# A change to a kernel

A Trainium2 kernel in raw Bass. Each change is traced through the code before it is run; then its result is given, and at the end why.

## The inputs

From the reference program:

~~~python
kernel_name = 'mk_seq_preln_d1_jaxref_r8_34bab7'
~~~

The reference program's inputs, by name, type and shape:

~~~text
L0_attn_x: float32 [2, 2048, 128]
L0_attn_in_W: float32 [128, 128]
L0_attn_in_b: float32 [128]
L0_attn_log_dt: float32 [128]
L0_attn_C: float32 [128, 32, 2]
L0_attn_log_A_real: float32 [128, 32]
L0_attn_A_imag: float32 [128, 32]
L0_attn_D_skip: float32 [128]
L0_attn_glu_W: float32 [256, 128]
L0_attn_glu_b: float32 [256]
L0_attn_out_W: float32 [128, 128]
L0_attn_out_b: float32 [128]
L0_ffn_router_w: float32 [128, 14]
L0_ffn_rms_w: float32 [14, 128]
L0_ffn_w1: float32 [14, 128, 256]
L0_ffn_w2: float32 [14, 256, 128]
L0_ffn_rms_w_s: float32 [2, 128]
L0_ffn_w1_s: float32 [2, 128, 256]
L0_ffn_w2_s: float32 [2, 256, 128]
~~~

## The kernel

This version passes the check below. Parts that the changes do not touch are left out, as marked.

~~~python
from contextlib import ExitStack
import numpy as np
import concourse.bass as bass
from concourse import mybir
F32 = mybir.dt.float32
U32 = mybir.dt.uint32
ALU = mybir.AluOpType
ACT = mybir.ActivationFunctionType
AX = mybir.AxisListType
P = 128
LN_EPS = 1e-5
RMS_EPS = 1.1920929e-07
PI = float(np.pi)
MAGIC = 12582912.0
LOG2E = float(np.log2(np.e))
LN2_HI = 0.693359375
LN2_LO = float(np.log(2.0) - 0.693359375)
TWO_PI = 6.2831850
FACT = [1.0, 1.0, 2.0, 6.0, 24.0, 120.0, 720.0, 5040.0, 40320.0, 362880.0]
def build_kernel(nc, x, in_w, in_b, log_dt, c_par, log_a, a_imag, d_skip, glu_w, glu_b,
                 out_w, out_b, router_w, rms_w, w1, w2, rms_ws, w1s, w2s, out):
    B, L, D = x.shape
    N = a_imag.shape[1]
    NT = B * L // P
    NC = L // P
    NPAIR = D // 2
    NG, HG = 4, D // 4
    PG = HG // 2
    NX = D // 4
    E, ES, HID = w1.shape[0], w1s.shape[0], w1.shape[2]
    EA, HC = E + ES, HID // P
    TOKENS = B * L
    ROUTES = 2 * TOKENS
    STEP = 6
    NBLK = -(-(ROUTES // P + E - 1) // STEP) * STEP
    UNROLL = 2 * STEP
    LOOPS = (NBLK - STEP) // UNROLL
    LOADS = NBLK - STEP + UNROLL
    RB = TOKENS // P + 1
    NULL = E * RB
    NROW = (NULL + 1) * P
    ROW = D + 2
    NOWHERE = 1 << 20
    CH = NT // 4
    TILES = 4
    RSQRT_SEED = float(0x5F1FFFF9)
    SH_FIRST = 18
    SH_TAIL = SH_FIRST + LOOPS
    WOVEN = 8
    SP_PADS = E - 4
    IN_BANKS, OUT_BANKS = (2, 0, 6), (3, 4, 5)
    HALF = NC // 2
    assert NT - SH_TAIL == 2 * TILES
    assert (NBLK - STEP) % UNROLL == 0 and (B, L, D, N) == (2, 2048, 128, 32) and (E, ES, HID) == (14, 2, 256)
    ctx = ExitStack()
    with ctx:
        def sb(name, shape, dt=F32):
            return ctx.enter_context(nc.sbuf_tensor(name, shape, dt))
        def sem(name):
            return ctx.enter_context(nc.semaphore(name))
        bank = [ctx.enter_context(nc.psum_tensor(f"bank{i}", [P, 512], F32)) for i in range(8)]
        x_sb = sb("x_sb", [P, NT, D])
        xn = sb("xn", [P, NT, D])
        xnT = sb("xnT", [P, 2, 512])
        u = sb("u", [P, D, NT])
        v1 = sb("v1", [P, D, 2, N])
        v2 = sb("v2", [P, NPAIR, P])
        area = sb("area", [P, 13312])
        v2_flat = v2[:].rearrange("p q s -> p (q s)")
        xn_flat = xn[:].rearrange("p i d -> p (i d)")
        abb = [a_.rearrange("p (h c) -> p h c", h=HG) for a_ in
               (area[:, 0:2048], area[:, 2048:4096], xn_flat[:, 0:2048], xn_flat[:, 2048:4096])]
        mag = area[:, 4096:8192].rearrange("p (g m) -> p g m", g=NG)
        trig = [t_.rearrange("p (r m) -> p r m", r=2) for t_ in
                (area[:, 8192:10240], area[:, 10240:12288], area[:, 0:2048], area[:, 2048:4096])]
        rnd = area[:, 12288:13312]
        s_bd = sb("s_bd", [P, NPAIR, 2, NT])
        st = sb("st", [P, 2, NX, NT])
        v1_flat = v1[:].rearrange("p h r n -> p (h r n)")
        hank = [h_.rearrange("p (h t) -> p h t", h=HG)
                for h_ in (area[:, 8192:12288], xn_flat, area[:, 0:4096], area[:, 4096:8192])]
        yq = area[:, 0:4096]
        y_sb = xn
        w1_sb = v1_flat[:, 4096:8192].rearrange("p (e m) -> p e m", e=EA)
        w2_sb = v1_flat[:, 0:4096].rearrange("p (e c d) -> p e c d", e=EA, c=HC)
        h0T = v2_flat[:, 0:4096]
        yT = v2_flat[:, 4096:5120].rearrange("p (z m) -> p z m", z=2)
        aT = v2_flat[:, 5120:6144].rearrange("p (z m) -> p z m", z=2)
        sg = v2_flat[:, 6144:7168].rearrange("p (z m) -> p z m", z=2)
        ga = v2_flat[:, 7168:8192].rearrange("p (z m) -> p z m", z=2)
        hx = area[:, 0:NT * 2 * ROW].rearrange("p (i k c) -> p i k c", i=NT, k=2)
        u_flat = u[:].rearrange("p h c -> p (h c)")
        lg, lgm, gt = [u_flat[:, 64 * i:64 * i + TILES * E].rearrange("p (i e) -> p i e", e=E) for i in range(3)]
        oh, sel = [u_flat[:, 192 + 128 * i:192 + 128 * i + 2 * TILES * E].rearrange("p (k i e) -> p k i e", k=2, e=E)
                   for i in range(2)]
        seen, upto, first = [u_flat[:, 448 + 128 * i:448 + 128 * i + (TILES + 1) * E].rearrange("p (e i) -> p e i", e=E)
                             for i in range(3)]
        best = u_flat[:, 896:896 + 8 * TILES].rearrange("p (i n) -> p i n", i=TILES)
        which = u_flat[:, 960:960 + 8 * TILES].bitcast(U32).rearrange("p (i n) -> p i n", i=TILES)
        x2T = u_flat[:, 2048:3072].rearrange("p (z m) -> p z m", z=2)
        w2h = u_flat[:, 3584:4096].rearrange("p (e d) -> p e d", e=ES * HC)
        ended = u_flat[:, 1024:1024 + E]
        cols = u_flat[:, 1056:1058]
        xs = area[:, NT * 2 * ROW:NT * 2 * ROW + UNROLL * ROW].rearrange("p (z c) -> p z c", z=UNROLL)
        xsT = xn_flat[:, 0:768].rearrange("p (z c) -> p z c", z=3)
        act_sb = xn_flat[:, 768:2304].rearrange("p (z c) -> p z c", z=3)
# ... lines 107 to 109 left out
        wc = v2_flat[:, 5120:8192].rearrange("p (z w c) -> p z w c", z=STEP, w=2)
        yl = area[:, 0:8192].rearrange("p (k i d) -> p k i d", k=2, i=NT)
        ident = sb("ident", [P, P])
        exch = sb("exch", [P, P])
# ... lines 114 to 149 left out
        ksb = xnT[:].rearrange("p z m -> p (z m)").rearrange("p (g m) -> p g m", g=NG)
        stats = sb("stats", [P, NT, 6])
        mv = sb("mv", [P, NT, 2])
        ve = sb("ve", [P, NT])
        wsum = sb("wsum", [P, 1])
        rstdr = sb("rstdr", [P, NT])
        shift = sb("shift", [P, CH, 4])
        glubh = sb("glubh", [P, 1])
        rs0 = sb("rs0", [P, NT])
        rs1 = sb("rs1", [P, NT])
        rstd = sb("rstd", [P, NT])
        nmr = sb("nmr", [P, NT])
        rs2 = sb("rs2", [P, NT])
        rs1p = sb("rs1p", [P, NT])
        cbig_flat = cbig[:].rearrange("p q m -> p (q m)")
        upper, ones = cbig_flat[:, 0:P], cbig_flat[:, P:2 * P]
# ... lines 166 to 183 left out
        xs_dram = nc.dram_tensor("xs_dram", [NROW, ROW], F32, kind="Internal")
        y_dram = nc.dram_tensor("y_dram", [ROUTES, D], F32, kind="Internal")
        ab_dram = nc.dram_tensor("ab_dram", [D, 2 * N], F32, kind="Internal")
        kp_dram = nc.dram_tensor("kp_dram", [NG * P, 256], F32, kind="Internal")
# ... lines 188 to 260 left out
        ga_ready = sem("ga_ready")
        h0_ready = sem("h0_ready")
        ids_ready = sem("ids_ready")
        hx_ready = sem("hx_ready")
        hT_ps = sem("hT_ps")
        hT_ready = sem("hT_ready")
        r_ps = sem("r_ps")
        rwm_ps = sem("rwm_ps")
        rwc_ready = sem("rwc_ready")
        x2T_ps = sem("x2T_ps")
        x2T_ready = sem("x2T_ready")
        w2h_ready = sem("w2h_ready")
        tanh_ready = sem("tanh_ready")
        gated = sem("gated")
        ptab_ready = sem("ptab_ready")
        cols_ready = sem("cols_ready")
        rows_ps = sem("rows_ps")
        count_ps = sem("count_ps")
        iota_ready = sem("iota_ready")
        lg_ready = sem("lg_ready")
        ex_ready = sem("ex_ready")
        m_ready = sem("m_ready")
        rank_ps = sem("rank_ps")
        rank_used = sem("rank_used")
        pos_ready = sem("pos_ready")
        sh_ps = sem("sh_ps")
        sh_ready = sem("sh_ready")
        so_ps = sem("so_ps")
        so_added = sem("so_added")
        rows_out = sem("rows_out")
        xs_in = [sem(f"xs_in{z}") for z in range(UNROLL)]
        pool_turn = sem("pool_turn")
        xt_ps = sem("xt_ps")
        xt_ready = sem("xt_ready")
        wc_ready = sem("wc_ready")
        hid_ps = sem("hid_ps")
        act_ready = sem("act_ready")
        yb_ps = sem("yb_ps")
        yb_ready = sem("yb_ready")
        yb_out = [sem(f"yb_out{z}") for z in range(STEP)]
        low_in = [sem(f"low_in{c}") for c in range(CH // 2)]
        high_in = [sem(f"high_in{c}") for c in range(CH)]
        sum_ready = sem("sum_ready")
        out_done = sem("out_done")
        def in_bank(u_):
            if WOVEN <= u_ < SH_FIRST:
                return IN_BANKS[(u_ - WOVEN) % 3]
            return {WOVEN - 3: 2, WOVEN - 1: 3}.get(u_, 6)
        def out_bank(u_):
            return OUT_BANKS[(u_ - WOVEN) // 4] if u_ >= WOVEN else 5 if u_ >= WOVEN - 3 else 7
        def tail_in(u_):
            return u_ % 2
        def tail_out(u_):
            return 6 + (u_ - SH_TAIL) // TILES
        def out_at(u_):
            return P * ((u_ - WOVEN) % 4) if u_ >= WOVEN else P * (u_ - (WOVEN - 3)) if u_ >= WOVEN - 3 else P + P * (u_ % 2)
        x_tok = x.rearrange("b (c p) d -> p (b c) d", p=P)
        y_tok = y_dram.ap().rearrange("(k p i) d -> p k i d", p=P, k=2)
        def table_product(engine, g, r):
            return engine.tensor_tensor(v1[:, g * HG:(g + 1) * HG, r], mag[:, g].rearrange("p (h n) -> p h n", h=HG),
                                        trig[g][:, r].rearrange("p (h n) -> p h n", h=HG), ALU.mult)
        def state_copy(k, r, lo, hi):
            m, e = k // 2, k % 2
            dst = s_bd[64 * e + 32 * r:64 * e + 32 * r + 32, m::2, e, :].rearrange("p x (b c) -> p x b c", b=B)
            src = st[32 * k:32 * k + 32, r].rearrange("p x (b c) -> p x b c", b=B)
            return dst[:, :, :, lo + 1:hi + 1], src[:, :, :, lo:hi]
        def y_tiles(i):
            return y_sb[:, :, 16 * i:16 * i + 16].rearrange("p c (x k) -> p c x k", k=4)
        block = ctx.enter_context(nc.Block())
        @block.sync
        def _(sp):
            sp.dma_start(p33[:, 0:1], log_dt.rearrange("(h o) -> h o", o=1)).then_inc(par_in, 16)
            sp.dma_start(p33[:, 1:N + 1], log_a).then_inc(par_in, 16)
            sp.dma_start(aim[:], a_imag).then_inc(par_in, 16)
            sp.dma_start(cpar[:], c_par).then_inc(par_in, 16)
            def load_x(g):
                sp.dma_start(x_sb[:, 8 * g:8 * g + 8, :], x_tok[:, 8 * g:8 * g + 8, :]).then_inc(x_in[g], 16)
            for g in range(4):
                load_x(g)
            sp.wait_ge(ab_ready, 1)
            sp.dma_start(ab_dram.ap(), ab[:].rearrange("p a n -> p (a n)")).then_inc(ab_out, 16)
            sp.wait_ge(ab_out, 16)
            for g in range(NG):
                src = bass.AP(ab_dram, g * HG * 2 * N, [[0, P], [1, HG * 2 * N]])
                sp.dma_start(abb[g].rearrange("p h c -> p (h c)"), src).then_inc(abb_in[g], 16)
            sp.wait_ge(dskip_zero, 1)
            for b in range(4):
                sp.dma_start(dskip[32 * b:32 * b + 8, :], d_skip.rearrange("(g b r) -> b r g", g=NG, b=4)[b],
                             allow_slow_non_contiguous=True).then_inc(dskip_in, 16)
            for g in range(NG):
                if g == 0:
                    sp.wait_ge(v1_dve, 4)
                elif g == 1:
                    sp.wait_ge(mag_ready, NG)
                    sp.wait_ge(abb_used, NG)
                else:
                    sp.wait_ge(v1_dve, 2 * NG)
                sp.wait_ge(kp_out[g], 16)
                for b in range(4):
                    src = bass.AP(kp_dram, (g * P + 32 * b) * 256, [[1, P], [256, 8], [1, P]])
                    sp.dma_start(hank[g][:, 8 * b:8 * b + 8, :], src).then_inc(hank_in[g], 16)
            sp.wait_ge(xinit_ready, 1)
            sp.dma_start(xs_dram.ap()[NULL * P:NROW, :], xinit[:]).then_inc(pads_out, 16)
            sp.wait_ge(b_ps, NG)
            sp.wait_ge(v2_ps, 16)
            sp.dma_start(w1_sb[:, 0:E], w1.rearrange("e p m -> p e m")).then_inc(ew_in, 16)
            sp.dma_start(w1_sb[:, E:EA], w1s.rearrange("e p m -> p e m")).then_inc(ew_in, 16)
# ... lines 368 to 379 left out
            def block_places(first, n):
                _, places = nc.values_load_multi_w_load_instructions(
                    btab[0:1, bass.ds(first, n)], engines=[mybir.EngineType.SP], min_val=0, max_val=NULL)
                return places
            def load_rows(first, z0, n=4):
                load_blocks(block_places(first, n), z0)
            def load_blocks(places, z0):
                for z, r in enumerate(places, z0):
                    sp.dma_start(xs[:, z, :], xs_rows[:, bass.ds(r, 1), :]
                                 .rearrange("p b c -> p (b c)")).then_inc(xs_in[z], 16)
            first_places = [block_places(z, 4) for z in range(0, UNROLL, 4)]
            sp.wait_ge(rows_out, 16 * 2 * NT)
            for z, places in enumerate(first_places):
                load_blocks(places, 4 * z)
            def written(k, least):
                _, counts = nc.values_load_multi_w_load_instructions(
                    ltab[0:1, k], engines=[mybir.EngineType.SP], min_val=32 * (least // UNROLL), max_val=32 * (LOOPS + 1))
                return counts
            sp.wait_ge(ltab_ready, 1)
            low, high = written(0, TOKENS // P), written(1, ROUTES // P)
# ... lines 400 to 421 left out
            for c in range(CH):
                rows = slice(4 * c, 4 * c + 4)
                sp.wait_ge(sum_ready, c + 1)
                sp.dma_start(out_tok[:, rows], x_sb[:, rows]).then_inc(out_done, 16)
            for z in range(UNROLL):
                sp.wait_ge(xs_in[z], 16 * (LOOPS + (z < STEP + 4)))
# ... lines 428 to 431 left out
        def _(pool):
            g_ = nc.gpsimd
            steps = [0]
            def link(ins):
                steps[0] += 1
                ins.then_inc(pool_step, 1)
                pool.wait_ge(pool_step, steps[0])
# ... lines 439 to 454 left out
            pool.wait_ge(ab_ready, 1)
            link(ts(ey[:], ab[:, 0, :], -24.0, 1.0 / 32, ALU.max, ALU.mult))
            link(ts(em[:], ey[:], 1.0 / FACT[9], None, ALU.mult))
            for k in (8, 7, 6, 5, 4, 3, 2, 1):
# ... lines 459 to 514 left out
            for g in range(4):
                rows = slice(8 * g, 8 * g + 8)
                g_.tensor_tensor(x_sb[:, rows], x_sb[:, rows], outb_bc[:].unsqueeze(1).broadcast_to([P, 8, D]),
                                 ALU.add).then_inc(r0_ready, 1)
            pool.wait_ge(yq_ps, 8)
            ids = hx[:, :, :, D:D + 1].bitcast(U32).rearrange("p i k o -> p i (k o)")
            g_.iota(ids, pattern=[[1, NT], [0, 2]], base=0, channel_multiplier=NT).then_inc(ids_ready, 1)
            pool.wait_ge(t0_ps, NG)
            g_.iota(seen[:, :, 0], pattern=[[RB, E]], base=0, channel_multiplier=0, allow_small_or_imprecise_dtypes=True)
# ... lines 524 to 539 left out
            def send_block(z):
                pool.indirect_dma_start(out=y_dram.ap(), out_offset=bass.IndirectOffsetOnAxis(ap=ybi[:, z:z + 1].bitcast(U32), axis=0),
                                        in_=yb[:, z, :], in_offset=None, bounds_check=last_row,
                                        oob_is_err=False).then_inc(yb_out[z // 2], 16)
# ... lines 544 to 552 left out
        def _(dve):
            v = nc.vector
            steps = [0]
            def link(ins):
                steps[0] += 1
                ins.then_inc(dve_step, 1)
                dve.wait_ge(dve_step, steps[0])
# ... lines 560 to 564 left out
            dve.wait_ge(par_in, 64)
            link(v.tensor_scalar(p33[:], p33[:], -87.0, 88.0, ALU.max, ALU.min))
            link(v.tensor_scalar(z33[:], p33[:], LOG2E, MAGIC + 127.0, ALU.mult, ALU.add))
            link(v.tensor_scalar(q33[:], z33[:], -(MAGIC + 127.0), None, ALU.add))
# ... lines 569 to 589 left out
            def ln_stats(g):
                dve.wait_ge(x_in[g], 16)
                for i in range(8 * g, 8 * g + 8):
                    last = v.bn_stats(stats[:, i, :], x_sb[:, i, :])
                link(last)
            def ln_scale():
# ... lines 596 to 630 left out
            def evict_u(i):
                dve.wait_ge(u_ps, i + 1)
                for c in range(4):
                    last = v.scalar_tensor_tensor(out=u[:, :, 4 * i + c], in0=bank[(i + 2) % 8][:, P * c:P * c + P],
                                                  scalar=rstdr[:, 4 * i + c:4 * i + c + 1], in1=inb_bc[:],
                                                  op0=ALU.mult, op1=ALU.add)
                last.then_inc(u_ready, 1)
            def products(g):
                dve.wait_ge(mag_ready, g + 1)
                dve.wait_ge(trig_ready, g + 1)
                table_product(v, g, 0).then_inc(v1_dve, 1)
                table_product(v, g, 1).then_inc(v1_dve, 1)
# ... lines 643 to 670 left out
            def weigh_states(g):
                dve.wait_ge(b_ps, g + 1)
                x_ = slice(8 * g, 8 * g + 8)
                shape = [P, 2, 8, NT]
                own = bank[g][:].rearrange("p (r x c) -> p r x c", r=2, x=8)
                cross = rnd[:, 512 * (g % 2):512 * (g % 2) + 512].rearrange("p (r x c) -> p r x c", r=2, x=8)
                v.tensor_tensor(st[:, :, x_], lw[:, 1:3, x_].unsqueeze(3).broadcast_to(shape), own, ALU.mult)
                link(v.tensor_tensor(cross, lw[:, 5, x_].unsqueeze(1).unsqueeze(3).broadcast_to(shape), own[:, ::-1], ALU.mult))
                v.tensor_tensor(st[:, :, x_], st[:, :, x_], cross, ALU.add).then_inc(st_dve, 1)
# ... lines 680 to 701 left out
            last.then_inc(sbd_dve, 1)
            for i in range(25, NT):
                last = v.tensor_scalar(x_sb[:, i, :], x_sb[:, i, :], rs1p[:, i:i + 1], nmr[:, i:i + 1], ALU.mult, ALU.add)
            last.then_inc(x0_ready, 1)
            for i in range(1, 8, 2):
                dve.wait_ge(yq_ps, i + 1)
                v.tensor_copy(y_tiles(i), bank[i][:].rearrange("p (x k c) -> p c x k", x=4, k=4)).then_inc(y_dve, 1)
            def glu(c):
                dve.wait_ge(ga_ready, c + 1)
                dve.wait_ge(sg_ready, c + 1)
                if c >= 2:
                    dve.wait_ge(o_ps, c - 1)
                v.scalar_tensor_tensor(out=aT[:, c % 2], in0=sg[:, c % 2], scalar=1.0, in1=ga[:, c % 2],
                                       op0=ALU.add, op1=ALU.mult).then_inc(aT_ready, 1)
            def over_experts(a):
                return a.unsqueeze(2).broadcast_to([P, TILES, E])
            after, nb, cnb, wgt = [x_[:] for x_ in e14]
            def gate_shared(u_):
                dve.wait_ge(tanh_ready, u_ + 1)
                z = half[u_ % 3].rearrange("p e m -> p (e m)")
                v.scalar_tensor_tensor(out=z, in0=z, scalar=1.0, in1=bank[in_bank(u_)][:],
                                       op0=ALU.add, op1=ALU.mult).then_inc(gated, 1)
            def add_group(u_, n):
                dve.wait_ge(so_ps, u_ + n)
                v.tensor_tensor(x_sb[:, u_:u_ + n], bank[out_bank(u_)][:, out_at(u_):out_at(u_) + P * n]
                                .rearrange("p (i d) -> p i d", i=n), x_sb[:, u_:u_ + n], ALU.add).then_inc(so_added, n)
            def chunk_step(c, r, unit):
                norm, routes = c < CH, 0 <= r < CH
# ... lines 730 to 732 left out
                if routes:
# ... lines 734 to 740 left out
                    for i in range(TILES):
                        v.max(best[:, i, :], lg[:, i, :])
                if norm:
                    dve.wait_ge(o_ps, c + 1)
                    v.tensor_tensor(x_sb[:, k], bank[4][:].rearrange("p (i d) -> p i d", i=TILES), x_sb[:, k],
                                    ALU.add).then_inc(x2_ready, 1)
                v.drain()
# ... lines 748 to 754 left out
                if norm:
                    for i in range(TILES * c, TILES * c + TILES):
                        v.bn_stats(stats[:, i, :], x_sb[:, i, :])
                if unit >= 0:
                    gate_shared(unit)
# ... lines 760 to 836 left out
            def add_looped(u_):
                dve.wait_ge(so_ps, u_ + 1)
                row = x_sb[:, bass.ds(u_, 1), :].rearrange("p i d -> p (i d)")
                v.tensor_tensor(row, bank[7][:, P:P + D], row, ALU.add).then_inc(so_added, 1)
            dve.wait_ge(rwm_ps, 1)
            v.scalar_tensor_tensor(out=rw[:], in0=bank[1][:, 0:E], scalar=-1.0 / D, in1=rw[:],
# ... lines 843 to 867 left out
            v.tensor_reduce(cols[:, 1:2], nb, AX.X, ALU.add)
            v.drain()
            v.tensor_tensor(cols[:, 1:2], cols[:, 1:2], srow[:], ALU.add).then_inc(cols_ready, 1)
            dve.wait_ge(rows_ps, 1)
            v.tensor_scalar(etab[0:1, :], bank[1][0:1, P:P + NBLK + STEP], float(HID), None, ALU.mult)
            v.tensor_scalar(btab[0:1, :], bank[1][0:1, 2 * P:2 * P + LOADS], float(NULL), None, ALU.min)
            for k in range(2):
                v.tensor_scalar(last_of[0:1, k], iota_e[0:1, 0:UNROLL:2], cnb[0:1, E - 2 + k:E - 1 + k], -1.0 / UNROLL,
                                ALU.subtract, ALU.mult)
            v.drain()
            v.engine_nop().then_inc(btab_ready, 1)
            v.tensor_scalar(last_of[0:1], last_of[0:1], (UNROLL - 1) / UNROLL - 0.5 + 1.0 / (2 * UNROLL), MAGIC, ALU.add, ALU.add)
            v.drain()
            v.tensor_scalar(ltab[0:1], last_of[0:1], -MAGIC, 32.0, ALU.add, ALU.mult)
            v.drain()
            v.engine_nop().then_inc(ltab_ready, 1)
            dve.wait_ge(o_ps, CH)
            v.engine_nop().then_inc(yb_ready, 2)
            def fetch_weights(at, z):
                r = dve.value_load(etab[0:1, bass.ds(at, 1)], min_val=0, max_val=(E - 1) * HID)
                v.tensor_copy(wc[:, z % STEP], v1_flat.rearrange("p (w m) -> p w m", w=2)[:, :, bass.ds(r, HID)]).then_inc(wc_ready, 1)
            dve.wait_ge(w1_ready, CH)
            dve.wait_ge(ew2_in, 16 * 2 * HC)
            fetch_weights(0, 0)
            fetch_weights(1, 1)
            add_group(WOVEN - 3, 3)
            fetch_weights(2, 2)
            fetch_weights(3, 3)
            for u_ in range(WOVEN, SH_FIRST, 4):
                add_group(u_, min(4, SH_FIRST - u_))
                if u_ == WOVEN:
                    fetch_weights(4, 4)
                    fetch_weights(5, 5)
            def finish_pair(q, p):
                row = z = 2 * p % UNROLL
                dve.wait_ge(yb_ps, q + 4)
                v.tensor_copy(ybi[:, z:z + 2].bitcast(U32), xs[:, row:row + 2, D].bitcast(U32))
                v.tensor_tensor(yb[:, z:z + 2], bank[4 + p % 2][:, 0:2 * D].rearrange("p (j d) -> p j d", j=2),
                                xs[:, row:row + 2, D + 1:D + 2].broadcast_to([P, 2, D]), ALU.mult).then_inc(yb_ready, 2)
                for j in range(2):
                    fetch_weights(q * 2 + (STEP + j), z + j)
            def finish_again(q, p, sent):
                dve.wait_ge(yb_out[p], sent)
                finish_pair(q, p)
            for p in range(STEP):
                finish_pair(p, p)
            add_looped(SH_FIRST)
            with dve.Fori(0, LOOPS - 1) as it:
                for p in range(UNROLL // 2):
                    finish_again(it * (UNROLL // 2) + (STEP + p), p, it * 32 + 32)
                add_looped(it + (SH_FIRST + 1))
            for p in range(STEP // 2):
                finish_again((LOOPS - 1) * (UNROLL // 2) + STEP + p, p, 32 * LOOPS)
            def add_tail(u_):
                dve.wait_ge(so_ps, u_ + TILES)
                v.tensor_tensor(x_sb[:, u_:u_ + TILES], bank[tail_out(u_)][:].rearrange("p (i d) -> p i d", i=TILES),
                                x_sb[:, u_:u_ + TILES], ALU.add).then_inc(so_added, TILES)
                dve.wait_ge(so_added, u_ + TILES)
            dve.wait_ge(so_added, SH_TAIL)
            for c in range(CH):
                rows = slice(4 * c, 4 * c + 4)
                if c % 2 == 0:
                    dve.wait_ge(low_in[c // 2], 16)
                last = v.tensor_tensor(x_sb[:, rows], x_sb[:, rows], yl[:, 0, rows], ALU.add)
            link(last)
            for c in range(CH):
                rows = slice(4 * c, 4 * c + 4)
                if TILES * c >= SH_TAIL:
                    add_tail(TILES * c)
                dve.wait_ge(high_in[c], 16)
                v.tensor_tensor(x_sb[:, rows], x_sb[:, rows], yl[:, 1, rows], ALU.add).then_inc(sum_ready, 1)
        @block.scalar
        def _(act):
            a = nc.scalar
            steps = [0]
            def link(ins):
                steps[0] += 1
                ins.then_inc(act_step, 1)
                act.wait_ge(act_step, steps[0])
            act.dma_start(wnat[:, 0, :], in_w).then_inc(w_in, 16)
            act.dma_start(wnat[:, 1:3, :], glu_w.rearrange("(c p) h -> p c h", p=P)).then_inc(w_in, 16)
            act.dma_start(wnat[:, 3, :], out_w).then_inc(w_in, 16)
            act.dma_start(inb_bc[:], in_b.partition_broadcast(P)).then_inc(b_in, 16)
            act.dma_start(outb_bc[:], out_b.partition_broadcast(P)).then_inc(b_in, 16)
            act.dma_start(glub[:], glu_b.rearrange("(c p) -> p c", p=P), allow_slow_non_contiguous=True).then_inc(b_in, 16)
            act.dma_start(rmsn[0:E, :], rms_w).then_inc(rms_in, 16)
            act.dma_start(rmsn[E:EA, :], rms_ws).then_inc(rms_in, 16)
            act.dma_start(rw[:], router_w).then_inc(rms_in, 16)
            def evict_xnT(i):
                act.wait_ge(xnT_ps, i + 1)
                if i >= 2:
                    act.wait_ge(u_ps, i - 1)
                a.copy(xnT[:, i % 2, :], bank[i % 2][:]).then_inc(xnT_ready, 1)
            act.wait_ge(const_ready, 1)
            act.wait_ge(wT_ps, 1)
            a.copy(wT[:, 0:3].rearrange("p c m -> p (c m)"), bank[4][:, 0:3 * P])
            a.activation(wT[:, 3], bank[4][:, 3 * P:4 * P], ACT.Copy, scale=0.5).then_inc(wT_ready, 1)
            def magnitude(g):
                act.wait_ge(abb_in[g], 16)
                a.activation(mag[:, g].rearrange("p (h n) -> p h n", h=HG), abb[g][:, :, 0:N], ACT.Exp,
                             scale=srow[:, 0:1]).then_inc(mag_ready, 1)
            def sines(g):
                act.wait_ge(arg_ready, g + 1)
                a.activation(trig[g][:, 1], trig[g][:, 1], ACT.Sin, scale=TWO_PI)
                a.activation(trig[g][:, 0], trig[g][:, 0], ACT.Sin, scale=-TWO_PI,
                             bias=halfpi[:]).then_inc(trig_ready, 1)
            for i in range(2):
                evict_xnT(i)
            act.wait_ge(ab_ready, 1)
            a.activation(mag128[:], ab[:, 0, :], ACT.Exp, scale=float(P))
            act.wait_ge(turns_ready, 1)
            a.activation(sn[:], fr[:], ACT.Sin, scale=TWO_PI)
            a.activation(cs128[:], frq[:, 1, :], ACT.Sin, scale=-TWO_PI, bias=halfpi[:])
            a.activation(sh[:], fr[:, 0, :], ACT.Sin, scale=TWO_PI / 2).then_inc(psin_ready, 1)
            for i in range(2, 5):
                evict_xnT(i)
            magnitude(0)
            evict_xnT(5)
            magnitude(1)
            evict_xnT(6)
            evict_xnT(7)
            act.wait_ge(rev_ps, 1)
            a.copy(rstdr[:], bank[1][:, 0:NT]).then_inc(rev_ready, 1)
            magnitude(2)
            magnitude(3)
            def evict_v2(g):
                for i in range(4 * g, 4 * g + 4):
                    act.wait_ge(v2_ps, i + 1)
                    a.copy(v2[:, 4 * i:4 * i + 4, :], bank[4 + i % 3][:]
                           .rearrange("p (q s) -> p q s", q=4)).then_inc(v2_act, 1)
            def evict_k(g):
                act.wait_ge(k_ps, g + 1)
                link(a.copy(ksb[:, g, 127:255], bank[7][:, 0:P]))
                a.activation(ksb[:, g, 127:128], bank[7][:, 0:1], ACT.Identity,
                             bias=dskip[:, g:g + 1]).then_inc(k_ready, 1)
                act.wait_ge(k_ready, g + 1)
                act.dma_start(kp_dram.ap()[g * P:(g + 1) * P, :], ksb[:, g, :]).then_inc(kp_out[g], 16)
            def add_norm(lo, hi):
                for i in range(lo, hi):
                    last = a.activation(x_sb[:, i, :], x_sb[:, i, :], ACT.Identity, bias=nmr[:, i:i + 1],
                                        scale=rs1p[:, i:i + 1])
                return last
            sines(0)
            sines(1)
# ... lines 1012 to 1032 left out
            def copy_states(ks, lo, hi):
                for k in ks:
                    for r in range(2):
                        dst, src = state_copy(k, r, lo, hi)
                        last = a.copy(dst, src)
                return last
            act.wait_ge(sbd_zero, 1)
            add_norm(16, 23)
# ... lines 1041 to 1047 left out
            def gelu(i):
                act.wait_ge(y_ps, i + 1)
                a.activation(yq[:, 512 * i:512 * i + 512], bank[i][:], ACT.Gelu).then_inc(yq_ready, 1)
# ... lines 1051 to 1058 left out
            def copy_yT(c):
                act.wait_ge(yT_ps, c + 1)
                if c >= 2:
                    act.wait_ge(ag_ps, c - 1)
                a.copy(yT[:, c % 2], bank[0][:]).then_inc(yT_ready, 1)
            def gate_glu(c):
                act.wait_ge(ag_ps, c + 1)
                if c >= 2:
                    act.wait_ge(aT_ready, c - 1)
                a.activation(ga[:, c % 2], bank[2][:], ACT.Identity, bias=glub[:, 0:1]).then_inc(ga_ready, 1)
                a.activation(sg[:, c % 2], bank[3][:], ACT.Tanh, bias=glubh[:], scale=0.5).then_inc(sg_ready, 1)
            def normalise(c):
                act.wait_ge(scale_ready, c + 1)
                k = slice(4 * c, 4 * c + 4)
                for i in range(4):
                    last = a.activation(hx[:, 4 * c + i, 0, 0:D], x_sb[:, 4 * c + i, :], ACT.Identity,
                                        bias=shift[:, c, i:i + 1], scale=roots[:, c, 0, i:i + 1])
                last.then_inc(h0_ready, 1)
                act.wait_ge(h0_ready, c + 1)
                a.copy(hx[:, k, 1, 0:D], hx[:, k, 0, 0:D]).then_inc(hx_ready, 1)
            def copy_h0T(c):
                act.wait_ge(hT_ps, c + 1)
                a.copy(h0T[:, 512 * c:512 * c + 512], bank[0][:]).then_inc(hT_ready, 1)
            def copy_x2T(c):
                act.wait_ge(x2T_ps, c + 1)
                if c >= 2:
                    act.wait_ge(r_ps, c - 1)
                a.copy(x2T[:, c % 2], bank[5][:]).then_inc(x2T_ready, 1)
            def tanh_shared(u_):
                act.wait_ge(sh_ps, u_ + 1)
                if u_ >= 3:
                    act.wait_ge(so_ps, u_ - 2)
                a.activation(half[u_ % 3].rearrange("p e m -> p (e m)"), bank[in_bank(u_)][:], ACT.Tanh,
                             scale=0.5).then_inc(tanh_ready, 1)
            def exp_logits(c):
                act.wait_ge(lg_ready, c + 1)
                if c:
                    act.wait_ge(pos_ready, c)
                a.activation(e2[:], less[:], ACT.Exp)
                a.activation(gt, lgm, ACT.Exp).then_inc(ex_ready, 1)
# ... lines 1099 to 1104 left out
            for i in range(CH + 1):
                if i >= 1:
                    exp_logits(i - 1)
                if i < CH:
                    copy_x2T(i)
                if i >= 1:
                    copy_h0T(i - 1)
                if i == CH - 1:
                    tanh_shared(WOVEN - 3)
                if i < CH:
                    if i == 0:
                        act.wait_ge(ew_in, 32)
                    if i == 1:
                        act.wait_ge(ew2_in, 16 * 2 * HC)
                        a.activation(w2h, w2_sb[:, E:EA].rearrange("p e c d -> p (e c) d"), ACT.Copy,
                                     scale=0.5).then_inc(w2h_ready, 1)
                    for e in (E, E + 1) if i == 0 else (2 * i - 2, 2 * i - 1):
                        last = a.activation(w1_sb[:, e, :], w1_sb[:, e, :], ACT.Copy, scale=rmsT[:, e:e + 1])
                    last.then_inc(w1_ready, 1)
                    normalise(i)
                if i >= 2:
                    tanh_shared(i - 2 if i < CH - 1 else i - 1)
                if i + 3 < CH:
                    copy_yT(i + 3)
                if i + 2 < CH:
                    gate_glu(i + 2)
            def silu_shared(u_, z, at):
                act.wait_ge(sh_ps, u_ + 1)
                a.activation(ysh[:, z].rearrange("p e m -> p (e m)"), bank[at][:], ACT.Silu).then_inc(sh_ready, 1)
            a.activation(spare[:], zero[:], ACT.Silu)
            act.wait_ge(gated, WOVEN)
            a.nop().then_inc(sh_ready, WOVEN)
            for u_ in range(WOVEN, SH_FIRST):
                act.wait_ge(sh_ps, u_ + 1)
                act.wait_ge(so_ps, u_ - 2)
                a.activation(half[u_ % 3].rearrange("p e m -> p (e m)"), bank[in_bank(u_)][:], ACT.Silu).then_inc(sh_ready, 1)
                e = SP_PADS + u_ - WOVEN
                if e < E:
                    if e == SP_PADS:
                        act.wait_ge(ptab_ready, 1)
                    r = act.value_load(ptab[0:1, e:e + 1], min_val=0, max_val=(NULL - 1) * P)
                    act.dma_start(xs_dram.ap()[bass.ds(r, P), :], xinit[:]).then_inc(pads_out, 16)
            a.nop().then_inc(xt_ready, 2)
            a.nop().then_inc(act_ready, 2)
            def copy_xsT(q, p):
                act.wait_ge(xt_ps, q + 1)
                act.wait_ge(hid_ps, q + 1)
                a.copy(xsT[:, p % 3], bank[p % 2][:, 0:2 * P]).then_inc(xt_ready, 1)
            def silu(q, p):
                act.wait_ge(hid_ps, q + 4)
                act.wait_ge(yb_ps, q + 1)
                a.activation(act_sb[:, p % 3], bank[2 + p % 2][:], ACT.Silu).then_inc(act_ready, 1)
            copy_xsT(0, 0)
            silu(0, 0)
            copy_xsT(1, 1)
            for p in range(STEP // 2):
                silu(p + 1, p + 1)
                copy_xsT(p + 2, p + 2)
            with act.Fori(0, LOOPS) as it:
                for p in range(UNROLL // 2):
                    copy_xsT(it * (UNROLL // 2) + (STEP // 2 + p + 2), STEP // 2 + p + 2)
                    silu(it * (UNROLL // 2) + (STEP // 2 + p + 1), STEP // 2 + p + 1)
                    if p == 0:
                        act.wait_ge(so_ps, it + SH_FIRST)
                        silu_shared(it + SH_FIRST, 0, 6)
            for u_ in range(SH_TAIL, NT):
                act.wait_ge(so_ps, u_ - 1)
                silu_shared(u_, u_ % 2, tail_in(u_))
        @block.tensor
        def _(pe):
            mm, tr = nc.tensor.matmul, nc.tensor.transpose
            def keep_busy(at, n):
                for _ in range(n):
                    mm(at, ident[:], wT[:, 0:2], start=True, stop=True)
            pe.wait_ge(const_ready, 1)
            pe.wait_ge(w_in, 48)
            pe.wait_ge(centred, 1)
            for c in range(4):
                last = tr(bank[4][:, P * c:P * c + P], wnat[:, c, :], ident[:])
            last.then_inc(wT_ps, 1)
            def turn_x(i):
                if i % 2 == 0:
                    pe.wait_ge(x_in[i // 2], 16)
                if i >= 2:
                    pe.wait_ge(xnT_ready, i - 1)
                for c in range(4):
                    last = mm(bank[i % 2][:, P * c:P * c + P], x_sb[:, 4 * i + c, :], exch[:], start=True, stop=True)
                last.then_inc(xnT_ps, 1)
            def project_in(i):
                pe.wait_ge(xnT_ready, i + 1)
                if i == 0:
                    pe.wait_ge(wT_ready, 1)
                if i == 7:
                    pe.wait_ge(rev_ready, 1)
                for c in range(4):
                    last = mm(bank[(i + 2) % 8][:, P * c:P * c + P], xnT[:, i % 2, P * c:P * c + P], wT[:, 0, :],
                              start=True, stop=True)
                last.then_inc(u_ps, 1)
            def states(g):
                pe.wait_ge(v1_dve, 2 * g + 2)
                pe.wait_ge(u_ready, 8)
                if g == 2:
                    pe.wait_ge(rms_ready, 1)
                if g == 3:
                    pe.wait_ge(cbig_ready, 1)
                for x_ in range(8):
                    for r in range(2):
                        for k in range(4):
                            h = HG * g + 4 * x_ + k
                            last = mm(bank[g][32 * k:32 * k + 32, 256 * r + 32 * x_:256 * r + 32 * x_ + 32],
                                      v1[:, h, r, :], u[:, h, :], start=True, stop=True)
                last.then_inc(b_ps, 1)
            def turn_tables(g):
                pe.wait_ge(v1_dve, 2 * g + 2)
                for i in range(4 * g, 4 * g + 4):
                    if i >= 3:
                        pe.wait_ge(v2_act, i - 2)
                    for q in range(4):
                        p = 4 * i + q
                        last = tr(bank[4 + i % 3][:, P * q:P * q + P], v1[:, 2 * p:2 * p + 2].rearrange("p h r n -> p (h r n)"), ident[:])
                    last.then_inc(v2_ps, 1)
            def impulse(g):
                if g == 0:
                    pe.wait_ge(cbig_ready, 1)
                else:
                    pe.wait_ge(k_ready, g)
                pe.wait_ge(v2_act, 4 * g + 4)
                for i in range(4):
                    for b in range(4):
                        p = PG * g + 4 * b + i
                        last = mm(bank[7][32 * b:32 * b + 8, 0:P], cbig[:, p, :], v2[:, p, :],
                                  start=(i == 0), stop=(i == 3), skip_group_check=True)
                last.then_inc(k_ps, 1)
            turn_x(0)
            for i in range(8):
                if i < 7:
                    turn_x(i + 1)
                if i == 7:
                    pe.wait_ge(xnT_ready, 8)
                    pe.wait_ge(scaled, 1)
                    mm(bank[1][:, 0:NT], exch[:], rstd[:], start=True, stop=True).then_inc(rev_ps, 1)
                project_in(i)
            pe.wait_ge(u_ready, 2)
# ... lines 1248 to 1281 left out
            def read_states(i):
                for p in range(8 * i, 8 * i + 8):
                    m, x_ = p % 2, p // 2
                    last = mm(bank[i][64 * m:64 * m + 64, P * (x_ % 4):P * (x_ % 4) + P],
                              s_bd[:, p].rearrange("p e c -> p (e c)"), v2[:, p, :],
                              start=False, stop=(x_ % 4 == 3), skip_group_check=True)
                last.then_inc(y_ps, 1)
            def turn_gelu(i):
                pe.wait_ge(yq_ready, i + 1)
                for q in range(4):
                    last = tr(bank[i][:, P * q:P * q + P], yq[:, 512 * i + P * q:512 * i + P * q + P], ident[:])
                last.then_inc(yq_ps, 1)
# ... lines 1294 to 1304 left out
            def turn_y(c):
                if c:
                    pe.wait_ge(yT_ready, c)
                if c >= 4:
                    pe.wait_ge(hT_ready, c - 3)
                for q in range(4):
                    last = tr(bank[0][:, P * q:P * q + P], y_sb[:, 4 * c + q, :], ident[:])
                last.then_inc(yT_ps, 1)
            def glu_products(c):
                pe.wait_ge(yT_ready, c + 1)
                if c:
                    pe.wait_ge(ga_ready, c)
                    pe.wait_ge(sg_ready, c)
                mm(bank[2][:], wT[:, 1, :], yT[:, c % 2], start=True, stop=True)
                mm(bank[3][:], wT[:, 2, :], yT[:, c % 2], start=True, stop=True).then_inc(ag_ps, 1)
            def project_out(c):
                pe.wait_ge(aT_ready, c + 1)
                if c:
                    pe.wait_ge(x2_ready, c)
                for q in range(4):
                    last = mm(bank[4][:, P * q:P * q + P], aT[:, c % 2, P * q:P * q + P], wT[:, 3, :], start=True, stop=True)
                last.then_inc(o_ps, 1)
            def turn_h0(c):
                pe.wait_ge(h0_ready, c + 1)
                pe.wait_ge(yT_ready, min(c + 4, CH))
                if c:
                    pe.wait_ge(hT_ready, c)
                for q in range(4):
                    last = tr(bank[0][:, P * q:P * q + P], hx[:, 4 * c + q, 0, 0:D], ident[:])
                last.then_inc(hT_ps, 1)
            def turn_x2(c):
                pe.wait_ge(x2_ready, c + 1)
                if c:
                    pe.wait_ge(x2T_ready, c)
                for q in range(4):
                    last = tr(bank[5][:, P * q:P * q + P], x_sb[:, 4 * c + q, :], ident[:])
                last.then_inc(x2T_ps, 1)
            def route(c):
                pe.wait_ge(x2T_ready, c + 1)
                pe.wait_ge(rwc_ready, 1)
                if c:
                    pe.wait_ge(lg_ready, c)
                for i in range(TILES):
                    last = mm(bank[1][:, E * i:E * i + E], x2T[:, c % 2, P * i:P * i + P], rw[:], start=True, stop=True)
                last.then_inc(r_ps, 1)
            def count_routes(c):
                pe.wait_ge(m_ready, c + 1)
                if c:
                    pe.wait_ge(pos_ready, c)
                here = bank[7][:, 0:TILES * E]
                mm(here, upper, seen[:, :, 1:TILES + 1].rearrange("p e i -> p i e"), start=True, stop=False)
                mm(here, ones, upto[:, :, 0:TILES].rearrange("p e i -> p i e"), start=False, stop=True).then_inc(rank_ps, 1)
# ... lines 1357 to 1377 left out
            def shared_out(u_):
                if u_ < WOVEN:
# ... lines 1380 to 1382 left out
                    elif 2 <= u_ < WOVEN - 3:
                        pe.wait_ge(so_added, u_ - 1)
                else:
                    pe.wait_ge(sh_ready, u_ + 1)
# ... lines 1387 to 1390 left out
                elif u_ == WOVEN + 8:
                    pe.wait_ge(so_added, WOVEN)
                for e in range(ES * HC):
                    last = mm(bank[out_bank(u_)][:, out_at(u_):out_at(u_) + D], half[u_ % 3][:, e, :],
                              w2h[:, e, :] if u_ < WOVEN else w2_sb[:, E + e // HC, e % HC, :],
                              start=(e == 0), stop=(e == ES * HC - 1))
                last.then_inc(so_ps, 1)
            turn_y(0)
            keep_busy(bank[4][:, 0:256], 1)
# ... lines 1400 to 1439 left out
            shared_out(WOVEN)
            shared_in(WOVEN + 3)
            pe.wait_ge(cols_ready, 1)
            mm(bank[1][0:1, P:2 * P], cols[:, 0:1], ident[:], start=True, stop=True)
            mm(bank[1][0:1, 2 * P:3 * P], cols[:, 1:2], ident[:], start=True, stop=True).then_inc(rows_ps, 1)
            pe.wait_ge(pos_ready, CH)
            for u_ in range(WOVEN + 1, SH_FIRST):
                shared_out(u_)
                if u_ + 3 < SH_FIRST:
                    shared_in(u_ + 3)
            pe.wait_ge(sh_ready, SH_FIRST)
            pe.wait_ge(x2_ready, CH)
            def shared_in_loop(u_):
                pe.wait_ge(sh_ready, u_)
                for e in range(ES * HC):
                    last = mm(bank[6][:, P * e:P * e + P], w1_sb[:, E + e // HC, P * (e % HC):P * (e % HC) + P],
                              h0T[:, bass.ds(u_ * P, P)], start=True, stop=True)
                last.then_inc(sh_ps, 1)
            def shared_out_loop(u_):
                pe.wait_ge(sh_ready, u_ + 1)
                for e in range(ES * HC):
                    last = mm(bank[7][:, P:P + D], ysh[:, 0, e, :],
                              w2_sb[:, E + e // HC, e % HC, :], start=(e == 0), stop=(e == ES * HC - 1))
                last.then_inc(so_ps, 1)
            pe.nop().then_inc(hid_ps, 3)
            pe.nop().then_inc(yb_ps, 3)
            def turn_rows(q, loads, p):
                for j in range(2):
                    pe.wait_ge(xs_in[(2 * p + j) % UNROLL], loads)
                pe.wait_ge(xt_ready, q + 1)
                for j in range(2):
                    last = tr(bank[p % 2][:, P * j:P * j + P], xs[:, (2 * p + j) % UNROLL, 0:D], ident[:])
                last.then_inc(xt_ps, 1)
            def first_matrix(q, p):
                pe.wait_ge(xt_ready, q + 3)
                pe.wait_ge(wc_ready, q * 2 + 2)
                pe.wait_ge(act_ready, q + 1)
                for j in range(2):
                    for c in range(HC):
                        last = mm(bank[2 + p % 2][:, HID * j + P * c:HID * j + P * c + P],
                                  wc[:, (2 * p + j) % STEP, 1, P * c:P * c + P], xsT[:, p % 3, P * j:P * j + P],
                                  start=True, stop=True)
                last.then_inc(hid_ps, 1)
            def second_matrix(q, p, kept=None):
                pe.wait_ge(act_ready, q + 3)
                if kept is not None:
                    pe.wait_ge(yb_ready, kept)
                for j in range(2):
                    for c in range(HC):
                        last = mm(bank[4 + p % 2][:, D * j:D * j + D], act_sb[:, p % 3, HID * j + P * c:HID * j + P * c + P],
                                  wc[:, (2 * p + j) % STEP, 0, P * c:P * c + P], start=(c == 0), stop=(c == HC - 1))
                last.then_inc(yb_ps, 1)
            turn_rows(0, 16, 0)
            pe.wait_ge(so_added, SH_FIRST)
            first_matrix(0, 0)
            turn_rows(1, 16, 1)
            for p in range(STEP // 2):
                second_matrix(p, p, 2 * p if p else None)
                first_matrix(p + 1, p + 1)
                turn_rows(p + 2, 16, p + 2)
            with pe.Fori(0, LOOPS) as it:
                for p in range(UNROLL // 2):
                    g = STEP // 2 + p
                    turn_rows(it * (UNROLL // 2) + (g + 2), it * 16 + 16 * (1 + 2 * (g + 2) // UNROLL), g + 2)
                    first_matrix(it * (UNROLL // 2) + (g + 1), g + 1)
                    second_matrix(it * (UNROLL // 2) + g, g, it * UNROLL + 2 * g)
                    if p == 0:
                        shared_in_loop(it + SH_FIRST)
                    if p == 1:
                        pe.wait_ge(so_added, it + SH_FIRST)
                        shared_out_loop(it + SH_FIRST)
            pe.wait_ge(xt_ready, NBLK // 2 + 4)
            pe.wait_ge(act_ready, NBLK // 2 + 3)
            pe.wait_ge(so_added, SH_TAIL)
            def tail_first(u_):
                pe.wait_ge(sh_ready, max(SH_TAIL, u_ - 1))
                for e in range(ES * HC):
                    last = mm(bank[tail_in(u_)][:, P * e:P * e + P], w1_sb[:, E + e // HC, P * (e % HC):P * (e % HC) + P],
                              h0T[:, P * u_:P * u_ + P], start=True, stop=True)
                last.then_inc(sh_ps, 1)
            def tail_second(u_):
                pe.wait_ge(sh_ready, u_ + 1)
                for e in range(ES * HC):
                    last = mm(bank[tail_out(u_)][:, D * (u_ % TILES):D * (u_ % TILES) + D], ysh[:, u_ % 2, e, :],
                              w2_sb[:, E + e // HC, e % HC, :], start=(e == 0), stop=(e == ES * HC - 1))
                last.then_inc(so_ps, 1)
            tail_first(SH_TAIL)
            for u_ in range(SH_TAIL, NT):
                if u_ + 1 < NT:
                    tail_first(u_ + 1)
                tail_second(u_)
_INS = ['L0_attn_x', 'L0_attn_in_W', 'L0_attn_in_b', 'L0_attn_log_dt', 'L0_attn_C', 'L0_attn_log_A_real',
        'L0_attn_A_imag', 'L0_attn_D_skip', 'L0_attn_glu_W', 'L0_attn_glu_b', 'L0_attn_out_W', 'L0_attn_out_b',
        'L0_ffn_router_w', 'L0_ffn_rms_w', 'L0_ffn_w1', 'L0_ffn_w2', 'L0_ffn_rms_w_s', 'L0_ffn_w1_s', 'L0_ffn_w2_s']
def kernel(**inputs):
    import concourse.bacc as bacc
    from concourse.bass_utils import run_bass_kernel_spmd
    nc = bacc.Bacc("TRN2", target_bir_lowering=False, num_devices=1)
    arrays, args = {}, []
    for name in _INS:
        a = np.ascontiguousarray(inputs[name])
        arrays[f"in_{name}"] = a
        args.append(nc.dram_tensor(f"in_{name}", a.shape, mybir.dt.from_np(a.dtype), kind="ExternalInput").ap())
    out = nc.dram_tensor("out_x", (2, 2048, 128), F32, kind="ExternalOutput").ap()
    build_kernel(nc, *args, out)
    r = run_bass_kernel_spmd(nc, [arrays], core_ids=[0])
    return r.results[0]["out_x"]
~~~

## The check

Each version is built for the chip and then run in the instruction-level simulator with its race detector on. The run must end, and the outputs must be finite and agree with the reference within bounds. A version can fail by a data race, a semaphore race, a deadlock, NaN or inf, wrong values, a read of memory that it has not written, or a refusal by the build. The simulator fills memory that was never written with NaN and refuses most reads of bytes that still belong to an earlier tile.

## Change 1, to the kernel above

~~~diff
--- before.py
+++ after.py
@@ -44,13 +44,13 @@
     CH = NT // 4
     TILES = 4
     RSQRT_SEED = float(0x5F1FFFF9)
-    SH_FIRST = 18
+    SH_FIRST = 20
     SH_TAIL = SH_FIRST + LOOPS
     WOVEN = 8
     SP_PADS = E - 4
     IN_BANKS, OUT_BANKS = (2, 0, 6), (3, 4, 5)
     HALF = NC // 2
-    assert NT - SH_TAIL == 2 * TILES
+    assert TILES < NT - SH_TAIL <= 2 * TILES
     assert (NBLK - STEP) % UNROLL == 0 and (B, L, D, N) == (2, 2048, 128, 32) and (E, ES, HID) == (14, 2, 256)
     ctx = ExitStack()
     with ctx:
@@ -311,7 +311,7 @@
         def tail_in(u_):
             return u_ % 2
         def tail_out(u_):
-            return 6 + (u_ - SH_TAIL) // TILES
+            return 6 + (u_ - (NT - 2 * TILES)) // TILES
         def out_at(u_):
             return P * ((u_ - WOVEN) % 4) if u_ >= WOVEN else P * (u_ - (WOVEN - 3)) if u_ >= WOVEN - 3 else P + P * (u_ % 2)
         x_tok = x.rearrange("b (c p) d -> p (b c) d", p=P)
@@ -918,11 +918,11 @@
                 add_looped(it + (SH_FIRST + 1))
             for p in range(STEP // 2):
                 finish_again((LOOPS - 1) * (UNROLL // 2) + STEP + p, p, 32 * LOOPS)
-            def add_tail(u_):
-                dve.wait_ge(so_ps, u_ + TILES)
-                v.tensor_tensor(x_sb[:, u_:u_ + TILES], bank[tail_out(u_)][:].rearrange("p (i d) -> p i d", i=TILES),
-                                x_sb[:, u_:u_ + TILES], ALU.add).then_inc(so_added, TILES)
-                dve.wait_ge(so_added, u_ + TILES)
+            def add_tail(u_, end):
+                dve.wait_ge(so_ps, end)
+                v.tensor_tensor(x_sb[:, u_:end], bank[tail_out(u_)][:, D * (u_ % TILES):].rearrange("p (i d) -> p i d", d=D),
+                                x_sb[:, u_:end], ALU.add).then_inc(so_added, end - u_)
+                dve.wait_ge(so_added, end)
             dve.wait_ge(so_added, SH_TAIL)
             for c in range(CH):
                 rows = slice(4 * c, 4 * c + 4)
@@ -932,8 +932,8 @@
             link(last)
             for c in range(CH):
                 rows = slice(4 * c, 4 * c + 4)
-                if TILES * c >= SH_TAIL:
-                    add_tail(TILES * c)
+                if TILES * (c + 1) > SH_TAIL:
+                    add_tail(max(SH_TAIL, TILES * c), TILES * (c + 1))
                 dve.wait_ge(high_in[c], 16)
                 v.tensor_tensor(x_sb[:, rows], x_sb[:, rows], yl[:, 1, rows], ALU.add).then_inc(sum_ready, 1)
         @block.scalar
@@ -1155,11 +1155,11 @@
                 act.wait_ge(yb_ps, q + 1)
                 a.activation(act_sb[:, p % 3], bank[2 + p % 2][:], ACT.Silu).then_inc(act_ready, 1)
             copy_xsT(0, 0)
+            copy_xsT(1, 1)
             silu(0, 0)
-            copy_xsT(1, 1)
             for p in range(STEP // 2):
+                copy_xsT(p + 2, p + 2)
                 silu(p + 1, p + 1)
-                copy_xsT(p + 2, p + 2)
             with act.Fori(0, LOOPS) as it:
                 for p in range(UNROLL // 2):
                     copy_xsT(it * (UNROLL // 2) + (STEP // 2 + p + 2), STEP // 2 + p + 2)
@@ -1490,13 +1490,14 @@
                                   wc[:, (2 * p + j) % STEP, 0, P * c:P * c + P], start=(c == 0), stop=(c == HC - 1))
                 last.then_inc(yb_ps, 1)
             turn_rows(0, 16, 0)
-            pe.wait_ge(so_added, SH_FIRST)
+            turn_rows(1, 16, 1)
             first_matrix(0, 0)
-            turn_rows(1, 16, 1)
             for p in range(STEP // 2):
+                turn_rows(p + 2, 16, p + 2)
+                first_matrix(p + 1, p + 1)
+                if p == 0:
+                    pe.wait_ge(so_added, SH_FIRST)
                 second_matrix(p, p, 2 * p if p else None)
-                first_matrix(p + 1, p + 1)
-                turn_rows(p + 2, 16, p + 2)
             with pe.Fori(0, LOOPS) as it:
                 for p in range(UNROLL // 2):
                     g = STEP // 2 + p
~~~

### Trace

1. Hunks in order.
- Constants: `SH_FIRST` 18→20, so `SH_TAIL` moves too; the assert is loosened.
- `tail_out`: bank choice 6/7 for the tail units.
- DVE `add_tail(u_, end)`: variable width, columns from `D * (u_ % TILES)`; `so_ps`, `so_added`, `x_sb`.
- DVE caller: the first tail group may start mid-chunk.
- ACT prologue: `copy_xsT` now one step ahead of `silu`; `xsT`, `act_sb`, banks 0-3, `xt_ready`, `act_ready`.
- PE prologue: `turn_rows` earlier, `first_matrix` before `second_matrix`, and `wait_ge(so_added, SH_FIRST)` moved from before `first_matrix(0, 0)` to just before `second_matrix(0, 0)`; banks 0-5.

2. Constants. TOKENS=4096, NT=32, CH=8, ROUTES=8192. 64+13=77 rounds to NBLK=78; UNROLL=12, LOOPS=72/12=6. SH_TAIL=26; NT-26=6, and 4<6<=8 holds. The woven units are 8..19. `in_bank(18)`=IN_BANKS[10%3]=0 and `in_bank(19)`=IN_BANKS[11%3]=6. `out_bank(18)` and `out_bank(19)` give OUT_BANKS[2]=5 at columns 2P and 3P, inside the bank. `add_group(16, min(4,4))` covers 16..19. `sh_ready` reaches 8+12=20, which `pe.wait_ge(sh_ready, SH_FIRST)` needs. The pads branch uses e=10..13 only, unaffected.

3. Does unit 18's read of bank 0 meet `turn_rows(0)`? PE waits `sh_ready`>=20 before any row turn; those increments sit on the silu activations reading banks 2, 0, 6. Closed by that wait.

4. Loop units. The loop handles 20..25. `shared_in_loop(20)` waits `sh_ready`>=20; ACT waits `so_ps`>=20; `shared_out_loop(20)` waits `so_added`>=20; DVE `add_looped(20)` waits `so_ps`>=21. In the last trip unit 25 makes `so_ps`=26, and `add_looped(26-1)` makes `so_added`=26. Counts agree.

5. Tail. `tail_out(26)`=6+2//4=6, 27→6, 28..31→7. Unit 26 writes bank 6 columns 256:384, unit 27 384:512. `add_tail(26, 28)` reads `bank[6][:, 256:]`, viewed as [P,2,128], matching `x_sb[:, 26:28]`. Chunk c=6: 28>26 gives (26,28); c=7 gives (28,32) with column start 0; c=5: 24>26 is false. The increments are 2 and 4, so `so_added` becomes 28 and 32, as waited. The operands are one PSUM input and one SBUF input on VectorE, legal. While DVE reads bank 6, PE may be writing bank 7: different banks.

6. `ysh` reuse at unit 26: `silu_shared(26, 0, 0)` waits only `so_ps`>=25, while unit 25 reads `ysh[:, 0]`. Is that a race? It also waits `sh_ps`>=27, produced by `tail_first(26)` after `pe.wait_ge(so_added, SH_TAIL)`=26, hence after unit 25's add. Unit 28 into slot 0 waits `so_ps`>=27. Closed.

7. Prologue deadlock check. Starts: `xt_ready`=2, `act_ready`=2, `hid_ps`=3, `yb_ps`=3, `yb_ready`=2.
PE: turn0, turn1, first0, turn2, first1, wait, second0, turn3, first2, second1, turn4, first3, second2.
ACT: copy0, copy1, silu0, copy2, silu1, copy3, silu2, copy4, silu3.
- turn2 needs `xt_ready`>=3: copy0. turn3 needs 4: copy1.
- first1 needs `xt_ready`>=4 (copy1), `act_ready`>=2 (initial).
- copy3 needs `hid_ps`>=4: first0. copy4 needs 5: first1.
- first2 needs `act_ready`>=3 (silu0) and `wc_ready`>=6, from `fetch_weights(4..5)`, before any `finish_pair`.
- first3 needs `wc_ready`>=8, from `finish_pair(0)`, which needs `yb_ps`>=4: second0, earlier on PE.
- second2 needs `yb_ready`>=4, again `finish_pair(0)`.
- silu3 needs `yb_ps`>=4: second0.
The following loop starts with turn5/first4/second3 and copy5/silu4. No cycle.

8. What did the moved wait protect? Bank by bank, starting with bank 1, which `turn_rows(1, 16, 1)` now writes before `so_added` is checked. DVE reads `bank[1]` for `etab` and `btab` and then drains before `btab_ready`. The row loads take their places from `btab`, and `turn_rows` waits `xs_in[2]` and `xs_in[3]`. SP's wait on `btab_ready` lies in left-out lines, but the `ltab`/`btab` use requires it; no fault is charged here.

9. Bank 2: `first_matrix(0, 0)` writes it. Its woven readers are ACT silus, covered by `sh_ready`>=20. Closed.

10. Bank 3: `first_matrix(1, 1)` writes `bank[2 + p % 2]` = bank 3, columns 0:512. Who reads bank 3 earlier? `OUT_BANKS[0]`=3 holds the outputs of units 8..11, all 512 columns, and DVE `add_group(8, 4)` reads them. That read increments `so_added` to 12. The DVE order is: fetch 0, fetch 1, `add_group(5, 3)`, fetch 2, fetch 3, `add_group(8, 4)`, fetch 4, fetch 5, and so on.

11. Which PE wait before first1 implies that read finished? `wc_ready`>=4 is met by `fetch_weights(3, 3)`, just before the read. `xt_ready`>=4 comes from ACT copy1, which waits only `xt_ps` and `hid_ps`. `act_ready`>=2 is met by the nop. `xs_in` depends on SP loads, with `rows_out` and tables made earlier on DVE. ACT's woven silus wait `so_ps`, a PE count. In `shared_out`, the printed `elif u_ == WOVEN + 8: pe.wait_ge(so_added, WOVEN)` asks for 8, not 12. Part of `shared_out` is left out; nothing printed supplies 12.

12. Could the old wait still cover it? It now stands after `first_matrix(p + 1, p + 1)` at p=0, directly before `second_matrix(0, 0)`. It covers banks 4 and 5 (units 12..19), but the bank 3 write has already been issued. In the old order, `so_added`>=18 preceded every one of these writes. So PE write of bank 3 and DVE read of bank 3 have no ordering path. The Trainium skill's PSUM page says TensorE write and VectorE access to one bank and quadrant at once is a collision error, not arbitrated. Even without overlap, nothing orders the overwrite behind the read.

13. Banks 4 and 5 remain guarded: second0 and second1 follow `so_added`>=20. `half`, `ysh` and `xsT` reuse show no new conflict: copy3 into `xsT[0]` follows first0 via `hid_ps`>=4.

14. Weighing: counts, shapes, the tail and the deadlock check all close. The one open item is bank 3, between `first_matrix(1, 1)` on PE and `add_group(8, 4)` on DVE. A simulated run might happen to read first, giving right values, but a detector of unordered accesses should report it. The forecast is a data race on PSUM bank 3, with the small reservation that a left-out line might order it.

Verdict before the run: it fails with a data race (chance of passing: 12 in 100).

### Result

The version failed with a data race.

~~~text
PsumBankConflict: PSUM bank conflict (core 0): PE WRITE(bank3) and the earlier DVE READ(bank3) both use PSUM bank 3, partitions 0-31, and nothing orders them: the earlier instruction is DVE instruction #642 and engine PE is only synchronized with DVE instructions through #641.
Prior Instruction I-2419 : DVE TensorTensor out=[dt.float32@x_sb_set+1024:[[4096, 128], [1, 512]]] in=[dt.float32@bank3_set:[[512, 128], [1, 512]], dt.float32@x_sb_set+1024:[[4096, 128], [1, 512]]] op=AluOpType.add  update:S[so_added]+=4
Current Instruction I-5077 :  PE Matmult wait:S[act_ready]>=2 out=[dt.float32@bank3_set:[[512, 128], [1, 128]]] in=[dt.float32@xn_set+256:[[4096, 128], [1, 128]], dt.float32@v2_set+6400:[[8192, 128], [1, 128]]] start_tensor_calc=True stop_tensor_calc=True tile_size=(128, 128) tile_position=(0, 0) 
~~~

## Trying a fix

Steps 10 to 12 found it. DVE instruction #642, I-2419, is `add_group(8, 4)`: `x_sb` offset 1024 is 8·128 and it adds 4 to `so_added`. I-5077 is `first_matrix(1, 1)`: `v2` offset 6400 is 5120+2·512+256. PE knows DVE only through #641; the moved wait must precede this matmul.

~~~diff
--- before.py
+++ after.py
@@ -1495,7 +1495,7 @@
             for p in range(STEP // 2):
                 turn_rows(p + 2, 16, p + 2)
-                first_matrix(p + 1, p + 1)
                 if p == 0:
                     pe.wait_ge(so_added, SH_FIRST)
+                first_matrix(p + 1, p + 1)
                 second_matrix(p, p, 2 * p if p else None)
             with pe.Fori(0, LOOPS) as it:
~~~

The wait for 20 now orders the adds of units 8 to 19, and so every read of banks 3, 4 and 5, before `first_matrix(1, 1)`. DVE reaches 20 before its first `finish_pair`, from `so_ps` counts PE has already issued, so no cycle arises. The early row turns and the first product stay ahead of the wait. What remains is a fault hidden behind this one, in the six-unit tail or in a left-out line; the counts there close. Chance of passing: 88 in 100.

The patched version passed the check.

The pass confirms that the missing order before `first_matrix(1, 1)` was the fault; the patched version was not run on a chip. It is a cure with more order than bank 3 needs: 12 would do there, and the overlap of that product with the adds of units 12 to 19 is given up. The forecast's "every read of banks 3, 4 and 5" holds only for the reads up to those adds: `silu` reads bank 3 and `finish_pair` reads banks 4 and 5 later.

## Why change 1 failed

The deciding rule is the message's: two engines' accesses to one PSUM bank and the same partitions need an order. Before the change, `so_added` >= 18 ahead of `first_matrix(0, 0)` gave it. The Trainium skill's PSUM page makes the rule real: an overlapping TensorE write and VectorE read of one bank and quadrant collide without arbitration. Even without overlap, the overwrite could destroy the sums of units 8 to 11 before DVE reads them. A chip is exposed to this, but the version was not run on one.

The trace in hindsight. The forecast was right. Step 11 decided it, by finding that `wc_ready` >= 4 is met just before the bank 3 read; step 12 then excluded the moved wait. The message settles the reservation about a left-out line: none orders the pair. Step 8 rested on left-out SP lines for the `btab_ready` order; the patched version also keeps `turn_rows(1, 16, 1)` ahead of its `so_added` wait, and the check finds no fault there.

To carry over. When a semaphore wait is moved later, list each PSUM bank and quadrant that the instructions now ahead of it access, and find for each what still orders them after the earlier accesses by other engines; a count raised by an instruction before such an access does not prove that the access has finished.
